# A change to a kernel

A Trainium2 kernel in raw Bass. Each change is traced through the code before it is run; then its result is given, and at the end why.

## The inputs

From the reference program:

~~~python
kernel_name = 'mk_vit_tower_d2_tok_img256_r4_139c4f'
~~~

The reference program's inputs, by name, type and shape:

~~~text
x: float32 [4, 64, 128, 64]
L0_tok_W: float32 [64, 1152]
L0_attn_q_weight: float32 [64, 64]
L0_ffn_route_id: int32 [64]
L0_ffn_Wi: float32 [128, 64]
L0_ffn_bi: float32 [128]
L0_ffn_Wr: float32 [2, 16, 128, 128]
L0_ffn_br: float32 [2, 16, 128]
L0_ffn_Ws: float32 [2, 1, 128, 128]
L0_ffn_bs: float32 [2, 1, 128]
L0_ffn_Wo: float32 [64, 128]
L0_ffn_bo: float32 [64]
L1_attn_A_real: float32 [64, 32]
L1_attn_A_imag: float32 [64, 32]
L1_attn_C_real: float32 [64, 32]
L1_attn_C_imag: float32 [64, 32]
L1_attn_D: float32 [64]
L1_ffn_router_w: float32 [8, 64]
L1_ffn_w1: float32 [8, 64, 64]
L1_ffn_b1: float32 [8, 64]
L1_ffn_w2: float32 [8, 64, 64]
L1_ffn_b2: float32 [8, 64]
~~~

## The kernel

This version passes the check below. Parts that the changes do not touch are left out, as marked.

~~~python
from contextlib import ExitStack
import math
import numpy as np
import concourse.bass as bass
from concourse import mybir
ALU = mybir.AluOpType
ACT = mybir.ActivationFunctionType
AX = mybir.AxisListType
F32 = mybir.dt.float32
BF16 = mybir.dt.bfloat16
I32 = mybir.dt.int32
ds = bass.ds
B, C, T_IN, V = 4, 64, 128, 64
D = 64
PATCH, STRIDE = 16, 8
NPATCH = T_IN // STRIDE
# ... lines 17 to 20 left out
L = V * NPATCH
P = 128
NT, NV = 4, 2
SLOTS = NT * NV
# ... lines 25 to 34 left out
SETS = RADIX // 2
# ... lines 36 to 40 left out
PC = 2 * D
POOL_G, VEC_G = 3, 10
EPS = 1e-5
# ... lines 44 to 101 left out
    cb, sb, cd, sd = c.copy(), s.copy(), c.copy(), s.copy()
# ... lines 103 to 142 left out
class Steps:
    def __init__(self, engine, sem):
        self.engine, self.sem, self.base, self.n = engine, sem, 0, 0
# ... lines 146 to 148 left out
    def wait(self):
        self.engine.wait_ge(self.sem, self.base + self.n)
    def seq(self, instruction):
        self.done(instruction)
        self.wait()
# ... lines 154 to 160 left out
def seq_of(ap, b):
    return ap[:, ds(b, 1)].rearrange("p x s d -> p (x s) d")
def small_of(ap, b):
    return ap[:, ds(b, 1)].rearrange("p x s -> p (x s)")
def over_last(ap, n):
    return ap.unsqueeze(2).to_broadcast([ap.shape[0], ap.shape[1], n])
def build_tower(nc, x, tok_w, q_w, route, wi, bi, wr, br, ws, bs, wo, bo, a_re, a_im, c_re, c_im, dvec,
                router_w, w1, b1, w2, b2, c_ident, c_dft, c_fwd, c_inv, c_phase, c_hilb, c_ramp, c_cols,
                c_off, c_quarter, c_first, c_sel, out, **taps):
    with ExitStack() as ctx:
        def sb(name, shape, dt=F32):
            return ctx.enter_context(nc.sbuf_tensor(name, shape, dt))
        def region(name, floats):
            return sb(name, [P, floats])
        def part(area, first, shape, dt=F32):
            floats = math.prod(shape[1:]) * mybir.dt.size(dt) // 4
            ap = area[0:shape[0], first:first + floats]
            if dt != F32:
                ap = ap.bitcast(dt)
            if len(shape) == 2:
                return ap
            names = ["x%d" % i for i in range(len(shape) - 1)]
            return ap.rearrange("p (%s) -> p %s" % (" ".join(names), " ".join(names)),
                                **dict(zip(names[1:], shape[2:])))
        def sem(name):
            return ctx.enter_context(nc.semaphore(name))
# ... lines 187 to 222 left out
        b2_f = sb("b2_f", [3 * MOE, D])
        b2_r = sb("b2_r", [3 * MOE, 2, D])
# ... lines 225 to 231 stand in the diff
        hilb = part(area, 0, [P, 3 * L])
        fwd = part(area, 3 * L, [P, NBLK, P])
        inv = part(area, 3 * L + NBLK * P, [P, NBLK, P])
        staged_odd = part(area, 0, [HID, GPB, HID + 1])
        area = region("area_g", GPB * (HID + 1))
# ... lines 237 to 239 left out
        gate_t = [part(area, i * L // 2, [3 * MOE, L], BF16) for i in range(2)]
        area = region("area_w", 4096)
# ... lines 242 to 245 left out
        even = part(area, 0, [P, SETS, PC])
# ... lines 247 to 250 left out
        result = [part(area, i * 512, [P, SLOTS, D]) for i in range(2)]
        area = region("area_t", LAYERS * (EXPERTS + 1) * (HID + 1))
        row_e = part(area, 0, [P, NS, P])
        table = part(area, 0, [HID, LAYERS, EXPERTS + 1, HID + 1])
        gelu = [part(area, i * L, [P, L]) for i in range(2)]
        gated = [part(area, (2 + i) * L, [P, L]) for i in range(2)]
        area = region("area_a", 4096)
        row_y = part(area, 0, [P, NS, P])
        att = [part(area, i * L, [P, L]) for i in range(4)]
        fly = part(area, 0, [P, 16, PC])
        xr = part(area, 16 * PC, [P, NX, PC])
        k_time = part(area, 28 * PC, [P, L // P, 1, D])
        area = region("area_b", 4096)
        par_raw = part(area, 0, [D, 4, 4, NS])
        row_z = part(area, 0, [P, NS, P])
# ... lines 266 to 271 stand in the diff
        col_e = part(area, NS * NCOL, [P, NS, NCOL])
        col_tab = part(area, 2 * NS * NCOL, [P, 2, NS, NCOL])
        col_z = part(area, 4 * NS * NCOL, [P, 2, NS, NCOL])
        q_s = [part(area, i * 3 * L // 2, [P, 3, L], BF16) for i in range(2)]
        q_rest = part(area, 3 * L, [P, L])
        u = part(area, 0, [P, L // P, 2, D])
        y_spec = part(area, 8 * PC, [P, SETS, 2, PC])
        z = part(area, 20 * PC, [P, SETS, 2, PC])
        sm_d, sm_p, sm_key, sm_c, *sm_one = [
            part(area, 32 * PC + i * 2 * SLOTS * MOE, [P, 2 * SLOTS, MOE]) for i in range(6)]
        area = region("area_q", 2 * L)
        s_im = part(area, 0, [P, 2 * L // P, D])
        s_re = part(area, L, [P, L // P, D])
        k_fm = part(area, L + L // 2, [P, NT * P])
        parts = [part(area, i * L, [P, SLOTS, 2, 2, D], BF16) for i in range(2)]
        area = region("area_f", 2 * NT * P)
        tok_fm = [part(area, i * NT * P, [P, NT * P]) for i in range(2)]
        pv_fm = [part(area, i * NT * P, [P, NT * P]) for i in range(2)]
        moe_fm = [part(area, i * NT * P, [P, NT * P]) for i in range(2)]
# ... lines 291 to 296 stand in the diff
        fm = [sb(f"fm{i}", [P, 2, L], BF16) for i in range(B)]
        dc = sb("dc", [1, D])
        centred = sb("centred", [P, SLOTS, D])
        ln_t = sb("ln", [P, B, SLOTS, D])
        ln = [ln_t[:, i] for i in range(B)]
        ln_rest = sb("ln_rest", [P, SLOTS, D])
# ... lines 303 to 306 left out
        sm_r = [sb(f"sm_r{i}", [P, 2 * SLOTS]) for i in range(5)]
        split = sb("split", [P, 2 * SLOTS, 3 * MOE], BF16)
# ... lines 309 to 314 left out
        acc_t = ctx.enter_context(nc.psum_tensor("acc", [P, 2, 512], F32))
        acc = [acc_t[:, i] for i in range(2)]
# ... lines 317 to 320 left out
        ve, ae, pe_s, ge = sem("dve_step"), sem("act_step"), sem("pe_step"), sem("pool_step")
        s = {n: sem(n) for n in (
            "weff_mm", "weff_ready", "tok_mm", "tok_copied", "tok_turned", "h_ready", "stats_ready",
# ... lines 324 to 330 stand in the diff
            "k_spec_ready", "k_mul_ready", "u_ready", "u_odd", "u_even", "u_dft", "u_prod", "y_ready", "z_mm",
# ... lines 332 to 341 stand in the diff
                     for w in range(first // PACK, (end - 1) // PACK + 1)}
# ... lines 343 to 349 left out
        def unit_staged(engine, unit):
            engine.wait_ge(s["staged_ready"], unit + 1)
            if unit >= 2:
                engine.wait_ge(s["staged_more"], unit - 1)
                engine.wait_ge(s["staged_act"], unit - 1)
# ... lines 355 to 361 stand in the diff
            sp.dma_start(ident[:], c_ident).then_inc(ld_tok, 16)
            sp.dma_start(dft[:], c_dft).then_inc(ld_tok, 16)
            sp.dma_start(tokw[:], tok_w.rearrange("(k o) (r c) -> (o r) k c", o=OSTACK, c=C)).then_inc(ld_tok, 16)
            def load_x(b, par):
                src = x[b].rearrange("c (n h q) v -> h c n (q v)", h=2, q=Q4)
                edge = x[b, :, T_IN - 1:T_IN, :]
                for hh in range(2):
# ... lines 369 to 371 left out
                    sp.dma_start(half[:, NPATCH], edge.to_broadcast([C, Q4, V])).then_inc(x_in[par], 16)
            for i, a in enumerate((a_re, a_im, c_re, c_im)):
                sp.dma_start(par_raw[:, i], a.unsqueeze(1).to_broadcast([D, 4, NS])).then_inc(ld_ssm, 16)
            for dst, src in ((ramp, c_ramp), (cols, c_cols), (off, c_off), (quarter, c_quarter)):
                sp.dma_start(dst[:], src).then_inc(ld_ssm, 16)
            load_x(0, 0)
            load_x(1, 1)
            for i in range(2):
                sp.dma_start(wq[i * D:(i + 1) * D], q_w.unsqueeze(1).to_broadcast([D, 2, D])).then_inc(ld_attn, 16)
# ... lines 381 to 392 left out
            sp.dma_start(bi_c[:], bi.unsqueeze(1)).then_inc(ld_ffn, 16)
            sp.dma_start(wo_raw[:], wo).then_inc(ld_ffn, 16)
            sp.dma_start(bo_b[:], bo.unsqueeze(0).to_broadcast([P, D])).then_inc(ld_ffn, 16)
            sp.dma_start(route_i[:], route.unsqueeze(0)).then_inc(ld_ffn, 16)
            sp.wait_ge(s["tok_mm"], B)
            for dst, src in ((hilb, c_hilb), (fwd, c_fwd), (inv, c_inv), (phase, c_phase)):
                sp.dma_start(dst[:], src).then_inc(ld_conv, 16)
            sp.dma_start(dc[:], dvec.unsqueeze(0)).then_inc(ld_conv, 16)
# ... lines 401 to 409 left out
            for b in range(B):
                sp.wait_ge(s["res_ready"], b + 3)
                dst = out[b].rearrange("(v t p) d -> p t v d", v=NV, t=NT)
                res = result[b % 2].rearrange("p (t v) d -> p t v d", v=NV)
                for v in range(NV):
                    sp.dma_start(dst[:, :, v], res[:, :, v]).then_inc(res_stored[b % 2], 16)
            for par in range(2):
                sp.wait_ge(res_stored[par], 16 * NV * B // 2)
        @block.tensor
        def _(pe):
# ... lines 420 to 475 left out
            def embedded_back(b):
                pe.wait_ge(s["tok_copied"], b + 3)
                pe.wait_ge(s["h_ready"], b + 1)
# ... lines 479 to 495 left out
            pe.wait_ge(s["h_ready"], B + 2)
# ... lines 497 to 501 left out
            pe.transpose(turn[1][:, 0:nb], b_raw[0:nb], ident[0:nb, 0:nb]).then_inc(s["wgt_turned"], 1)
            for g in range(LAYERS * EXPERTS // 8):
                if g == 0:
                    pe.wait_ge(s["s_ready"], 2)
                if g >= 2:
                    pe.wait_ge(s["wgt_ready"], g)
                for i in range(8):
                    last = pe.transpose(wide[g % 2][:, i * HID:(i + 1) * HID], wr_raw[:, g * 8 + i], ident[:])
                last.then_inc(s["wgt_turned"], 1)
# ... lines 511 to 520 left out
            pe.wait_ge(s["wgt_ready"], 1)
            transposes(turn[0], k_fm).then_inc(s["k_turned"], 1)
            pe.wait_ge(s["weights_split"], 1)
            pe.wait_ge(s["wgt_ready"], 1)
# ... lines 525 to 529 left out
            pe.transpose(acc[1][:, 16:16 + PAIRS], b1_raw[:], ident[0:PAIRS, 0:PAIRS]).then_inc(s["wgt_turned"], 1)
            pe.wait_ge(s["wgt_ready"], LAYERS * EXPERTS // 8 + 2)
# ... lines 532 to 546 left out
            def first_hidden(b):
# ... lines 548 to 550 left out
                last.then_inc(s["first_mm"], 1)
# ... lines 552 to 555 left out
            for b in range(B):
# ... lines 557 to 561 left out
                if b >= 2:
                    pe.wait_ge(s["h_ready"], B + b + 1)
# ... lines 564 to 588 left out
            def hidden(unit, relus):
                b, par = UNITS[unit][0], UNITS[unit][0] % 2
                pe.wait_ge(s["hid_relu"], relus)
                unit_staged(pe, unit)
                if unit < 2:
                    pe.wait_ge(s["att_ready"], 8 * B + 2)
                else:
                    pe.wait_ge(s["bias_added"], unit + 1)
                for g in range(GPB):
                    last = pe.matmul(wide[par][:, g * GTOK:(g + 1) * GTOK], staged[par][:, g, 0:HID],
                                     hid[par][:, g * GTOK:(g + 1) * GTOK], start=True, stop=True)
                last.then_inc(s["hid_mm"], 1)
            def ffn_out(b, relus):
                par = b % 2
                pe.wait_ge(s["hid_relu"], relus)
                for m in range(SLOTS):
                    k0 = (m % NV * NT + m // NV) * P
                    last = pe.matmul(acc[par][:, m * D:(m + 1) * D], hid[par][:, k0:k0 + P], wo_t[:], start=True, stop=True)
                last.then_inc(s["ffn_mm"], 1)
# ... lines 608 to 643 left out
            def down(b, qd):
                par = b % 2
                pe.wait_ge(s["gated_ready"], b * PAIRS + qd + 3)
# ... lines 647 to 658 left out
            def mixture(b):
                par = b % 2
                pe.wait_ge(s["gate_ready"], b + 1)
                for qd in range(PAIRS):
                    pe.wait_ge(s["gelu_ready"], b * PAIRS + qd + 1)
                    for v in range(NV):
                        last = in_parts(wide[0][:, v * 512:(v + 1) * 512], lambda i: w1_s[:, i, qd * P:(qd + 1) * P],
                                        lambda i: fm[b][:, i // 2, v * 512:(v + 1) * 512])
                    last.then_inc(s["up_mm"], 1)
                    pe.wait_ge(s["gated_ready"], b * PAIRS + qd + 2)
                    for v in range(NV):
                        last = pe.matmul(wide[1][:, v * 512:(v + 1) * 512], sel[:, qd, :],
                                         gate_t[par][:, v * 512:(v + 1) * 512], start=True, stop=True)
                    last.then_inc(s["gate_mm"], 1)
                    if qd == 0:
                        pe.wait_ge(s["res_ready"], b + 1)
                    else:
                        down(b, qd - 1)
                    if qd == 1 and b > 0:
                        mixture_back(b - 1)
                down(b, PAIRS - 1)
            hidden(0, 1)
            hidden(1, 2)
            pe.wait_ge(s["hid_relu"], 2)
            stack_tokens(B + 2, 0)
            hidden(2, 3)
            hidden(3, 4)
            pe.wait_ge(s["h_ready"], 2 * B + 1)
            ffn_out(0, 5)
            first_hidden(2)
            pe.wait_ge(s["h_ready"], 2 * B + 2)
            ffn_out(1, 6)
            pe.wait_ge(s["hid_relu"], 7)
            stack_tokens(B + 3, 1)
# ... lines 693 to 705 stand in the diff
            pe.wait_ge(s["z_copied"], SETS)
            forward(1)
# ... lines 708 to 712 left out
            pe.wait_ge(s["moe_bias_ready"], 1)
# ... lines 714 to 722 left out
        def _(act):
            step = Steps(act, ae)
            act.sem_inc(s["tok_copied"], 2)
            act.sem_inc(s["att_ready"], 2)
            act.sem_inc(s["gelu_ready"], 1)
# ... lines 728 to 744 left out
            act.activation(row_z[:], row_z[:], ACT.Sin, scale=-TURN).then_inc(s["sin_out"], 1)
            act.wait_ge(s["sin_in"], 2)
# ... lines 747 to 754 stand in the diff
                         ).then_inc(s["top_ready"], 1)
            def first_relu(b):
                act.wait_ge(s["first_mm"], b + 1)
# ... lines 758 to 765 left out
            n_im = 2 * L // P
            src = wide_t[:].rearrange("p x (y k) -> p (x y) k", k=512)[:, :, 0:16 * NTAB].rearrange(
                "p z (d e j) -> p e z d j", e=2, j=NTAB)
            for dst, j0, j1 in ((s_im, 0, n_im), (s_re, n_im, NTAB)):
                for dh in range(2):
                    to = dst.rearrange("p j (e z d) -> p e z d j", e=2, z=4)[:, dh]
# ... lines 772 to 776 left out
            top_parts(0, 0, ln[0], 2)
# ... lines 778 to 781 left out
            for b in range(B):
                for m in range(SLOTS):
# ... lines 784 to 806 left out
            def stage(unit):
                b, layer = UNITS[unit]
                act.wait_ge(s["bias_added"], unit + 1)
                stage_experts(act, act.copy, b, layer, VEC_G, GPB).then_inc(s["staged_act"], 1)
# ... lines 811 to 818 left out
            def gelus(b):
                for qd in range(PAIRS):
                    j = b * PAIRS + qd
                    act.wait_ge(s["up_mm"], j + 1)
                    act.wait_ge(s["gated_ready"], j + 1)
                    act.activation(gelu[qd % 2][:], wide[0], ACT.Gelu, bias=b1_t[:, qd:qd + 1]).then_inc(s["gelu_ready"], 1)
# ... lines 825 to 827 left out
            top_parts(B + 2, 0, ln[2], B + 4)
# ... lines 829 to 833 left out
            top_parts(B + 3, 1, ln[3], B + 5)
# ... lines 835 to 845 left out
            next_relu(6)
# ... lines 847 to 853 stand in the diff
            act.activation(sm_p, sm_d, ACT.Exp).then_inc(s["sm_exp"], 1)
# ... lines 855 to 861 stand in the diff
            act.activation(sm_p, sm_d, ACT.Exp).then_inc(s["sm_exp"], 1)
            gelus(1)
# ... lines 864 to 866 left out
        def _(dve):
            step = Steps(dve, ve)
            dve.sem_inc(s["h_ready"], 2)
            dve.sem_inc(s["pv_copied"], 2)
            dve.sem_inc(s["bias_added"], 2)
            dve.sem_inc(s["gated_ready"], 2)
            dve.sem_inc(s["stats_ready"], 1)
# ... lines 874 to 893 stand in the diff
                tt(f[1], src(1), src(7), ALU.subtract)
# ... lines 895 to 898 left out
                sst(f[6], f[4], 0.5, f[0], ALU.mult, ALU.add)
# ... lines 900 to 905 stand in the diff
                return sst(o[11], f[5], -COS30, f[7], ALU.mult, ALU.add)
            dve.wait_ge(s["par_turned"], 1)
            for dh in range(2):
                rows = slice(dh * 64, dh * 64 + 64)
# ... lines 910 to 918 left out
            step.seq(dve.tensor_tensor(row_y[:], ramp[:].unsqueeze(1).to_broadcast([P, NS, P]),
                                       over_last(turns[:], P), ALU.mult))
# ... lines 921 to 923 left out
            def by_col(i):
                return cols[:].unsqueeze(1).to_broadcast([P, NS, NCOL])
            dve.tensor_tensor(col_y[:], by_col(0), over_last(turns[:], NCOL), ALU.mult)
            step.seq(dve.tensor_tensor(col_e[:], by_col(0), over_last(lam[:], NCOL), ALU.mult))
            dve.sem_inc(s["tab_mul"], 1)
            for i in range(2):
                last = dve.tensor_tensor(col_tab[:, i], col_y[:], off[:, i].unsqueeze(1).to_broadcast([P, NS, NCOL]), ALU.add)
# ... lines 931 to 933 left out
            def embedded(b):
                dve.wait_ge(s["tok_turned"], b + 1)
                dve.tensor_copy(h[:, b], turn[b % 2].rearrange("p (s d) -> p s d", d=D)).then_inc(s["h_ready"], 1)
                dve.wait_ge(s["h_ready"], b + 3)
# ... lines 938 to 972 left out
            dve.wait_ge(s["wgt_turned"], 1)
            dve.tensor_tensor(base_t[:], turn[0][:, 0:2 * HID].rearrange("d (l h) -> d l h", l=LAYERS),
                              ident[:].unsqueeze(1).to_broadcast([P, LAYERS, P]), ALU.add)
            dve.tensor_copy(wi_f[:], turn[0][:, 256:256 + HID])
            dve.tensor_copy(wo_t[:], turn[0][:, 384:384 + D])
            dve.tensor_copy(b_t[:, 0:LAYERS * (EXPERTS + 1)], turn[1][:, 0:LAYERS * (EXPERTS + 1)]).then_inc(s["wgt_ready"], 1)
            dve.wait_ge(s["wgt_ready"], 1)
# ... lines 980 to 998 left out
            dve.tensor_copy(route_e[:], word).then_inc(s["route_ready"], 1)
            for g in range(LAYERS * EXPERTS // 8):
                layer, e0 = g // 2, (g % 2) * 8
                dve.wait_ge(s["wgt_turned"], g + 2)
                dve.tensor_tensor(table[:, layer, e0:e0 + 8, 0:HID], wide[g % 2].rearrange("d (e h) -> d e h", e=8),
                                  base_t[:, layer].unsqueeze(1).to_broadcast([P, 8, HID]), ALU.add).then_inc(s["wgt_ready"], 1)
            dve.wait_ge(s["k_turned"], 1)
            dve.wait_ge(s["s_ready"], 2)
            dve.tensor_tensor(k_time[:].rearrange("p (v t) x d -> p t v (x d)", v=NV),
                              turn[0].rearrange("p (t v d) -> p t v d", t=NT, v=NV),
# ... lines 1009 to 1016 stand in the diff
                step.seq(dve.tensor_tensor(ln_rest[:], src, parts[par][:, :, 0, 0], ALU.subtract))
                step.seq(dve.tensor_copy(parts[par][:, :, 0, 1], ln_rest[:]))
                dve.tensor_tensor(parts[par][:, :, 1, 1], ln_rest[:], parts[par][:, :, 0, 1],
                                  ALU.subtract).then_inc(s["parts_ready"], 1)
# ... lines 1021 to 1023 left out
            def query_parts(b):
                q = q_s[b % 2]
                low, high = slice(0, D), slice(D, P)
# ... lines 1027 to 1036 left out
            def residual(b):
                dve.wait_ge(s["pv_turned"], b + 1)
                hb = h[:, b]
                dve.tensor_tensor(hb, acc[b % 2].rearrange("p (s d) -> p s d", d=D), hb, ALU.add).then_inc(s["h_ready"], 1)
                dve.wait_ge(s["h_ready"], b + B + 3)
                stats(b, hb, 1)
            lower_parts(0, 0, ln[0], 2)
            copy_a(0, 0)
            dve.wait_ge(s["wgt_turned"], LAYERS * EXPERTS // 8 + 2)
            dve.tensor_copy(rw_f[:], acc[1][:, 0:MOE])
            dve.tensor_copy(b1_t[:], acc[1][:, 16:16 + PAIRS]).then_inc(s["wgt_ready"], 1)
# ... lines 1048 to 1061 left out
            def add_bias(unit):
# ... lines 1063 to 1065 left out
                dve.tensor_tensor(hid_in[par][:].rearrange("h (g t) -> h g t", g=GPB),
                                  wide[par].rearrange("h (g t) -> h g t", g=GPB),
                                  over_last(staged[par][:, :, HID], GTOK), ALU.add).then_inc(s["bias_added"], 1)
            def stage(unit):
                b, layer = UNITS[unit]
                dve.wait_ge(s["bias_added"], unit + 1)
                stage_experts(dve, dve.tensor_copy, b, layer, POOL_G, VEC_G).then_inc(s["staged_more"], 1)
            def ffn_residual(b):
                dve.wait_ge(s["ffn_mm"], b + 1)
                dve.wait_ge(s["bo_added"], b + 1)
                hb = h[:, b]
                dve.tensor_tensor(hb, acc[b % 2].rearrange("p (s d) -> p s d", d=D), hb, ALU.add).then_inc(s["h_ready"], 1)
                dve.wait_ge(s["h_ready"], b + 2 * B + 3)
                stats(b, hb, 2)
            def forward_odd(q):
                dve.wait_ge(s["ln_ready"], 2 * B + 2 * q + 3)
# ... lines 1082 to 1084 left out
            def products(q, residues):
                dve.wait_ge(s["u_dft"], q + 1)
                dve.wait_ge(s["k_mul_ready"], 1)
                for r in residues:
# ... lines 1089 to 1091 left out
                    for part_ in range(2):
                        dve.tensor_tensor(prod_a[r % 2][:, part_].rearrange("p (b d) -> p b d", b=2),
                                          src[:, part_ * PC:(part_ + 1) * PC].rearrange("p (b d) -> p b d", b=2),
                                          k_abd[:, r, part_].unsqueeze(1).to_broadcast([P, 2, D]), ALU.mult)
                    dve.tensor_tensor(prod_b[r % 2][:].rearrange("p c (b d) -> p (c b) d", b=2),
                                      src.rearrange("p (c b d) -> p (c b) d", c=2, b=2),
                                      k_abd[:, r, 2].unsqueeze(1).to_broadcast([P, 4, D]), ALU.mult).then_inc(s["u_prod"], 1)
            def inverse_odd(q):
                dve.wait_ge(s["z_copied"], (q + 1) * SETS)
# ... lines 1101 to 1108 stand in the diff
                step.seq(tt(f[3], zi[1], zi[5], ALU.subtract))
                sst(f[4], f[2], 0.5, zi[3], ALU.mult, ALU.add)
                step.seq(sst(f[5], f[0], 0.5, zr[3], ALU.mult, ALU.subtract))
                tt(odd[:, 0], f[0], zr[3], ALU.add)
                sst(odd[:, 1], f[1], COS30, f[4], ALU.mult, ALU.subtract)
                sst(odd[:, 2], f[3], -COS30, f[5], ALU.mult, ALU.add)
# ... lines 1115 to 1120 stand in the diff
                step.seq(dve.tensor_tensor(y_time[:, 6:8], even[:, 0:2], odd[:, 0:2], ALU.subtract))
                for par in range(2):
                    b = 2 * q + par
                    y = y_time.rearrange("p (v t) (b d) -> p t v b d", v=NV, b=2)[:, :, :, par]
                    h4 = h[:, b].rearrange("p (t v) d -> p t v d", v=NV)
                    dve.tensor_tensor(h4, h4, y, ALU.add).then_inc(s["h_ready"], 1)
                    dve.wait_ge(s["h_ready"], b + 3 * B + 3)
                    stats(b, h[:, b], 3)
            m1, m2, k1, tot, rec = (x_[:] for x_ in sm_r)
            def largest(src, top, one):
                weight = first_w[:].unsqueeze(1).to_broadcast([P, 2 * SLOTS, MOE])
                step.seq(dve.tensor_reduce(top, src, AX.X, ALU.max))
                step.seq(dve.tensor_tensor(sm_key, src, over_last(top, MOE), ALU.is_equal))
                step.seq(dve.tensor_tensor(sm_key, sm_key, weight, ALU.mult))
                step.seq(dve.tensor_reduce(k1, sm_key, AX.X, ALU.max))
                step.seq(dve.tensor_tensor(one, sm_key, over_last(k1, MOE), ALU.is_equal))
            def logits_less_max(q):
                dve.wait_ge(s["route_mm"], q + 1)
                logits = turn[0][:, 0:2 * SLOTS * MOE].rearrange("p (s e) -> p s e", e=MOE)
                step.seq(dve.tensor_reduce(m1, logits, AX.X, ALU.max))
                dve.tensor_tensor(sm_d, logits, over_last(m1, MOE), ALU.subtract).then_inc(s["sm_in"], 1)
            def probabilities(q):
# ... lines 1143 to 1145 left out
                step.seq(dve.tensor_tensor(sm_p, sm_p, over_last(rec, MOE), ALU.mult))
# ... lines 1147 to 1165 left out
            def gate_hidden(b, qd):
# ... lines 1167 to 1170 left out
                dve.tensor_tensor(gated[qd % 2][:], gelu[qd % 2][:], wide[1], ALU.mult).then_inc(s["gated_ready"], 1)
# ... lines 1172 to 1174 left out
            def result_of(b):
                dve.wait_ge(s["moe_turned"], b + 1)
                dve.wait_ge(s["bo_added"], b + B + 1)
                if b >= 2:
                    dve.wait_ge(res_stored[b % 2], 16 * NV * (b // 2))
                dve.tensor_tensor(result[b % 2][:], acc[b % 2].rearrange("p (s d) -> p s d", d=D), h[:, b],
                                  ALU.add).then_inc(s["res_ready"], 1)
            lower_parts(B + 2, 0, ln[2], B + 4)
# ... lines 1183 to 1187 left out
            lower_parts(B + 3, 1, ln[3], B + 5)
# ... lines 1189 to 1207 left out
            forward_odd(1)
            inverse_odd(0)
# ... lines 1210 to 1216 stand in the diff
            probabilities(0)
            top_two()
# ... lines 1219 to 1229 stand in the diff
                        probabilities(1)
                    if b == 1 and qd == 1:
                        top_two()
                    if b == 1 and qd == 2:
                        gates()
# ... lines 1235 to 1241 stand in the diff
                    gates_copied(2)
                    gates_copied(3)
            result_of(B - 1)
        @block.gpsimd
        def _(pool):
            step = Steps(pool, ge)
            pool.sem_inc(s["pv_step"], 4)
# ... lines 1249 to 1287 stand in the diff
                step.seq(pool.tensor_copy(dst[high, 2], dst[high, 0]))
                step.seq(tt(src, src, dst[:, 0], ALU.subtract))
                step.seq(pool.tensor_copy(dst[:, 1], src))
                tt(dst[low, 2], src[low], dst[low, 1], ALU.subtract).then_inc(s["weights_split"], 1)
# ... lines 1292 to 1296 left out
            split_weight(wq[:].rearrange("p c e -> p (c e)"), wq_s, 1)
# ... lines 1298 to 1309 stand in the diff
            for i, dst in enumerate((0, 2, 1)):
                step.wait()
                tt(k_mul[0][:], k_spec[:, :, 0], over_last(phase[:, 2 * i], D), ALU.mult)
                step.seq(tt(k_mul[1][:], k_spec[:, :, 1], over_last(phase[:, 2 * i + 1], D), ALU.mult))
                step.done(tt(k_abd[:, :, dst], k_mul[0][:], k_mul[1][:], ALU.add))
            step.wait()
            pool.sem_inc(s["k_mul_ready"], 1)
            pool.wait_ge(s["wgt_ready"], LAYERS * EXPERTS // 8 + 2)
# ... lines 1318 to 1325 left out
            pool.tensor_copy(b2_s[:, 2], b2_r[:, 1]).then_inc(s["moe_bias_ready"], 1)
            def stage(unit):
# ... lines 1328 to 1330 left out
                stage_experts(pool, pool.tensor_copy, b, layer, 0, POOL_G if unit >= 2 else GPB).then_inc(
# ... lines 1332 to 1349 stand in the diff
                if q:
                    pool.wait_ge(s["u_dft"], q)
                even_fly(lambda j: u[:, j].rearrange("p b d -> p (b d)"), xr, PC).then_inc(s["u_even"], 1)
            def spectrum_sums(q):
                for r in range(SETS):
# ... lines 1355 to 1358 left out
                    if r == 0:
                        step.seq(tt(y_spec[:, r, 0], a_[:, 0], b_[:, 1], ALU.subtract))
                        y0 = y_spec[0:1, 0, 0].rearrange("p (b d) -> p b d", b=2)
                        step.seq(tt(y0, y0, dc[:].unsqueeze(1).to_broadcast([1, 2, D]), ALU.add))
# ... lines 1363 to 1365 left out
            def inverse_even(q):
                pool.wait_ge(s["z_copied"], (q + 1) * SETS)
# ... lines 1368 to 1394 stand in the diff
            step.seq(pool.tensor_scalar(dc[:], dc[:], float(NFFT), 0.0, ALU.mult, ALU.add))
            pool.wait_ge(s["route_ready"], 1)
# ... lines 1397 to 1409 left out
            conv_tokens(2)
# ... lines 1411 to 1426 stand in the diff
    "x": "x", "L0_tok_W": "tok_w", "L0_attn_q_weight": "q_w", "L0_ffn_route_id": "route", "L0_ffn_Wi": "wi",
# ... lines 1428 to 1432 left out
def kernel(**inputs):
# ... lines 1434 to 1443 left out
    args["out"] = nc.dram_tensor("out_0", (B, L, D), F32, kind="ExternalOutput").ap()
# ... lines 1445 to 1447 left out
~~~

## The check

Each version is built for the chip and then run in the instruction-level simulator with its race detector on. The run must end, and the outputs must be finite and agree with the reference within bounds. A version can fail by a data race, a semaphore race, a deadlock, NaN or inf, wrong values, a read of memory that it has not written, or a refusal by the build. The simulator fills memory that was never written with NaN and refuses most reads of bytes that still belong to an earlier tile.

## Change 1, to the kernel above

~~~diff
--- before.py
+++ after.py
@@ -225,7 +225,6 @@
         b2_s = sb("b2_s", [3 * MOE, 3, D], BF16)
         first_w = sb("first_w", [P, MOE])
         sel = sb("sel", [3 * MOE, PAIRS, P], BF16)
-        minus_half = sb("minus_half", [P, SLOTS])
         area = region("area_x", 2 * (NPATCH + 1) * Q4 * V)
         x_one = (NPATCH + 1) * Q4 * V
         xs = [part(area, i * x_one, [P, NPATCH + 1, Q4, V]) for i in range(2)]
@@ -266,6 +265,7 @@
         beta = part(area, 0, [P, NS, P])
         hid = [part(area, i * L, [HID, L]) for i in range(2)]
         hid_in = [part(area, (2 + i) * L, [HID, L]) for i in range(2)]
+        vec_centred = part(area, L, [P, SLOTS, D])
         y_time = part(area, 0, [P, L // P, PC])
         area = region("area_s", 32 * PC + 6 * 2 * SLOTS * MOE)
         col_y = part(area, 0, [P, NS, NCOL])
@@ -291,6 +291,7 @@
         h = sb("h", [P, B, SLOTS, D])
         mean = sb("mean", [P, B, SLOTS])
         var = sb("var", [P, B, SLOTS])
+        minus_half = sb("minus_half", [P, 2, SLOTS])
         rstd = sb("rstd", [P, B, SLOTS])
         stat = sb("stat", [P, SLOTS, 6])
         st = [sb(f"st{i}", [P, SLOTS]) for i in range(5)]
@@ -324,7 +325,7 @@
             "ln_ready", "top_ready", "parts_ready", "ln_turned", "fm_a_ready", "fm_b_ready", "weights_split",
             "ident_ready", "q_top",
             "q_mm", "q_ready", "score_mm", "att_ready", "pv_step", "pv_mm", "pv_copied", "pv_turned",
-            "wgt_turned", "wgt_ready", "begun", "route_ready", "staged_ready", "bo_added",
+            "wgt_turned", "wgt_ready", "route_ready", "staged_ready", "bo_added",
             "hid_mm", "hid_relu", "bias_added", "ffn_mm", "staged_used",
             "par_turned", "tab_mul", "tab_ready", "exp_in", "exp_out", "sin_in", "sin_out",
             "s_mm", "s_ready", "hil_mm", "hil_copied", "k_turned", "k_ready", "k_fly", "k_dft",
@@ -332,10 +333,8 @@
             "z_copied", "even_ready", "route_mm", "sm_in", "sm_exp", "split_ready", "gate_turned",
             "gate_ready", "up_mm", "gelu_ready", "gate_mm", "gated_ready", "down_mm", "moe_copied",
             "moe_turned", "res_ready", "res_stored", "beta_ready", "alpha_ready", "small_turned",
-            "moe_bias_ready", "gate_step", "passed", "staged_more", "staged_act", "first_mm", "ln_copy_b")}
+            "moe_bias_ready", "gate_step", "staged_more", "staged_act", "first_mm", "moe_ln", "rstd_ready")}
         block = ctx.enter_context(nc.Block())
-        def stand_apart(engine):
-            engine.sem_inc(s["passed"], 1)
         def stage_experts(engine, copy, b, layer, first, end):
             words = {w: engine.value_load(route_e[0:1, b * (GPB // PACK) + w:b * (GPB // PACK) + w + 1], min_val=0,
                                           max_val=2 ** (ROUTE_BITS * PACK) - 1)
@@ -355,7 +354,7 @@
         wide_banks = [wide_t[:, r // 4, (r // 2 % 2) * 512 + (r % 2) * 256:(r // 2 % 2) * 512 + (r % 2) * 256 + 256]
                       for r in range(SETS)] + [wide_t[:, 1, 512:512 + 256]]
         turn_banks = [turn_t[:, r // 2, (r % 2) * 256:(r % 2) * 256 + 256] for r in range(4)] + [
-            acc_t[:, 0, i * 256:(i + 1) * 256] for i in range(2)]
+            acc_t[:, 1, i * 256:(i + 1) * 256] for i in range(2)]
         fwd_banks = [turn_banks, wide_banks]
         @block.sync
         def _(sp):
@@ -693,13 +692,12 @@
             first_hidden(3)
             hidden(4, 7)
             hidden(5, 8)
-            pe.wait_ge(s["h_ready"], 2 * B + 3)
+            hidden(6, 9)
+            pe.wait_ge(s["h_ready"], 2 * B + 4)
             forward(0)
-            hidden(6, 9)
             hidden(7, 10)
+            ffn_out(2, 11)
             pe.wait_ge(s["u_prod"], SETS)
-            ffn_out(2, 11)
-            pe.wait_ge(s["h_ready"], 2 * B + 4)
             ffn_out(3, 12)
             pe.wait_ge(s["bias_added"], 2 * B + 2)
             inverse(0)
@@ -747,8 +745,8 @@
             act.activation(col_tab[:], col_z[:], ACT.Sin, scale=-TURN).then_inc(s["sin_out"], 1)
             embedded_copy(2)
             embedded_copy(3)
-            def top_parts(n, par, src, ready):
-                act.wait_ge(s["ln_ready"], ready)
+            def top_parts(n, par, src, ready, of="ln_ready"):
+                act.wait_ge(s[of], ready)
                 if not isinstance(n, int) or n >= 2:
                     act.wait_ge(s["ln_turned"], n - 1)
                 act.copy(parts[par][:, :, :, 0], src.unsqueeze(2).to_broadcast([P, SLOTS, 2, D])
@@ -847,7 +845,7 @@
             next_relu(7)
             copy_z(0)
             for par in range(2):
-                top_parts(2 * B + par, par, ln[par], 3 * B + par + 2)
+                top_parts(2 * B + par, par, ln[par], par + 1, "moe_ln")
             for par in range(2):
                 copy_b(2 * B + par, par, par)
             act.wait_ge(s["sm_in"], 1)
@@ -855,7 +853,7 @@
             copy_z(1)
             gelus(0)
             for par in range(2):
-                top_parts(2 * B + 2 + par, par, ln[2 + par], 3 * B + par + 4)
+                top_parts(2 * B + 2 + par, par, ln[2 + par], par + 3, "moe_ln")
             for par in range(2):
                 copy_b(2 * B + 2 + par, par, 2 + par)
             act.wait_ge(s["sm_in"], 2)
@@ -874,20 +872,19 @@
             dve.sem_inc(s["res_ready"], 2)
             def stats(b, hb, stage):
                 dve.wait_ge(s["stats_ready"], b + stage * B + 1)
-                stand_apart(dve)
                 for m in range(SLOTS):
                     last = dve.bn_stats(stat[:, m, :], hb[:, m, :])
                 step.seq(last)
                 dve.tensor_tensor(st[0][:], stat[:, :, 1], stat[:, :, 4], ALU.add)
                 dve.tensor_tensor(st[1][:], stat[:, :, 1], stat[:, :, 4], ALU.subtract)
                 step.seq(dve.tensor_tensor(st[2][:], stat[:, :, 2], stat[:, :, 5], ALU.add))
-                dve.tensor_scalar(small_of(mean, b), st[0][:], 0.5, None, ALU.mult)
+                dve.tensor_scalar(mean[:, b], st[0][:], 0.5, None, ALU.mult)
                 step.seq(dve.tensor_tensor(st[3][:], st[1][:], st[1][:], ALU.mult))
                 step.seq(dve.scalar_tensor_tensor(st[4][:], st[3][:], D / 4.0, st[2][:], ALU.mult, ALU.add))
-                dve.tensor_scalar(small_of(var, b), st[4][:], 1.0 / D, EPS, ALU.mult, ALU.add).then_inc(s["stats_ready"], 1)
+                dve.tensor_scalar(var[:, b], st[4][:], 1.0 / D, EPS, ALU.mult, ALU.add).then_inc(s["stats_ready"], 1)
             STATS, PARTS = 4, 2
             def odd_fly(src, dst, n):
-                f = [fly[:, i, 0:n] for i in range(8)]
+                f = [fly[:, i, 0:n] for i in range(11)]
                 o = [dst[:, i, 0:n] for i in range(NX)]
                 tt, sst = dve.tensor_tensor, dve.scalar_tensor_tensor
                 tt(f[0], src(0), src(6), ALU.subtract)
@@ -900,6 +897,15 @@
                 tt(o[6], f[0], f[4], ALU.subtract)
                 tt(o[7], f[3], src(3), ALU.subtract)
                 step.seq(sst(f[7], f[3], 0.5, src(3), ALU.mult, ALU.add))
+                tt(f[8], src(0), src(6), ALU.add)
+                tt(f[9], src(1), src(7), ALU.add)
+                step.seq(tt(f[10], src(2), src(5), ALU.subtract))
+                tt(f[8], f[8], src(3), ALU.subtract)
+                step.seq(tt(f[9], f[9], src(4), ALU.subtract))
+                tt(o[5], f[9], f[10], ALU.add)
+                step.seq(tt(f[10], f[9], f[10], ALU.subtract))
+                tt(o[1], f[8], f[10], ALU.subtract)
+                sst(o[4], f[10], 0.5, f[8], ALU.mult, ALU.add)
                 sst(o[2], f[2], COS30, f[6], ALU.mult, ALU.add)
                 sst(o[3], f[5], COS30, f[7], ALU.mult, ALU.add)
                 sst(o[10], f[2], -COS30, f[6], ALU.mult, ALU.add)
@@ -1009,8 +1015,8 @@
                               s_re[:].rearrange("p (v t) d -> p t v d", v=NV), ALU.add).then_inc(s["k_ready"], 1)
             dve.wait_ge(s["k_ready"], 1)
             odd_fly(lambda j: k_time[:, j].rearrange("p x d -> p (x d)"), xr, D).then_inc(s["k_fly"], 1)
-            def lower_parts(n, par, src, ready):
-                dve.wait_ge(s["ln_ready"], ready)
+            def lower_parts(n, par, src, ready, of="ln_ready"):
+                dve.wait_ge(s[of], ready)
                 dve.wait_ge(s["top_ready"], n + 1)
                 if not isinstance(n, int) or n > 0:
                     dve.wait_ge(s["parts_ready"], n)
@@ -1101,8 +1107,18 @@
                 dve.wait_ge(s["u_odd"], 2)
                 zr = [z[:, r, 0] for r in range(SETS)]
                 zi = [z[:, r, 1] for r in range(SETS)]
-                f = [fly[:, i] for i in range(8)]
+                f = [fly[:, i] for i in range(11)]
                 tt, sst = dve.tensor_tensor, dve.scalar_tensor_tensor
+                sst(f[6], zr[4], -0.5, zr[0], ALU.mult, ALU.add)
+                step.seq(sst(f[7], zr[2], 0.5, zi[0], ALU.mult, ALU.subtract))
+                tt(f[8], f[6], zi[4], ALU.subtract)
+                tt(f[9], f[6], zi[4], ALU.add)
+                tt(f[10], f[7], zi[2], ALU.subtract)
+                step.seq(tt(f[5], f[7], zi[2], ALU.add))
+                tt(even[:, 1], f[8], f[10], ALU.add)
+                tt(even[:, 4], f[8], f[10], ALU.subtract)
+                tt(even[:, 2], f[9], f[5], ALU.subtract)
+                tt(even[:, 5], f[9], f[5], ALU.add)
                 tt(f[0], zr[1], zr[5], ALU.add)
                 tt(f[1], zr[1], zr[5], ALU.subtract)
                 tt(f[2], zi[1], zi[5], ALU.add)
@@ -1115,6 +1131,13 @@
                 tt(odd[:, 3], zi[3], f[2], ALU.subtract)
                 sst(odd[:, 4], f[3], -COS30, f[5], ALU.mult, ALU.subtract)
                 step.seq(sst(odd[:, 5], f[1], -COS30, f[4], ALU.mult, ALU.subtract))
+            def moe_tokens(b):
+                dve.wait_ge(s["stats_ready"], b + 3 * B + 2)
+                if b > 0:
+                    dve.wait_ge(s["moe_ln"], b)
+                step.seq(dve.tensor_tensor(vec_centred, h[:, b], over_last(mean[:, b], D), ALU.subtract))
+                dve.wait_ge(s["rstd_ready"], b // 2 + 1)
+                dve.tensor_tensor(ln[b], vec_centred, over_last(rstd[:, b], D), ALU.mult).then_inc(s["moe_ln"], 1)
             def combine(q):
                 dve.wait_ge(s["even_ready"], q + 1)
                 dve.tensor_tensor(y_time[:, 0:6], even, odd, ALU.add)
@@ -1210,7 +1233,8 @@
             combine(0)
             products(1, range(SETS))
             for par in range(2):
-                lower_parts(2 * B + par, par, ln[par], 3 * B + par + 2)
+                moe_tokens(par)
+                lower_parts(2 * B + par, par, ln[par], par + 1, "moe_ln")
                 copy_a(2 * B + par, par, par)
             dve.wait_ge(ld_moe, 16 * 11)
             logits_less_max(0)
@@ -1219,11 +1243,13 @@
             gates()
             gates_copied(0)
             gates_copied(1)
-            inverse_odd(1)
-            combine(1)
             for b in range(B):
                 for qd in range(PAIRS):
                     gate_hidden(b, qd)
+                    if b == 0 and qd == 0:
+                        inverse_odd(1)
+                    if b == 0 and qd == 1:
+                        combine(1)
                     if b > 0 and qd == 1:
                         result_of(b - 1)
                     if b == 1 and qd == 0:
@@ -1235,7 +1261,8 @@
                 mixture_copied(b)
                 if b == 0:
                     for par in range(2):
-                        lower_parts(2 * B + 2 + par, par, ln[2 + par], 3 * B + par + 4)
+                        moe_tokens(2 + par)
+                        lower_parts(2 * B + 2 + par, par, ln[2 + par], par + 3, "moe_ln")
                         copy_a(2 * B + 2 + par, par, 2 + par)
                     logits_less_max(1)
                 if b == 1:
@@ -1249,39 +1276,26 @@
             pool.sem_inc(s["down_mm"], 2)
             pool.sem_inc(s["ln_ready"], 1)
             tt = pool.tensor_tensor
-            pool.memset(minus_half[:], -0.5).then_inc(s["begun"], 1)
-            pool.wait_ge(s["begun"], 1)
-            def normalise(index, b, dst, waits):
+            step.seq(pool.memset(minus_half[:], -0.5))
+            def normalise(index, b, dst):
                 pool.wait_ge(s["stats_ready"], index + 2)
-                stand_apart(pool)
-                tt(small_of(rstd, b), small_of(var, b), minus_half[:], ALU.pow)
                 pool.wait_ge(s["ln_ready"], index + 1)
-                stand_apart(pool)
-                step.seq(tt(centred[:], seq_of(h, b), over_last(small_of(mean, b), D), ALU.subtract))
-                waits()
-                stand_apart(pool)
-                return tt(dst, centred[:], over_last(small_of(rstd, b), D), ALU.mult)
+                tt(rstd[:, b], var[:, b], minus_half[:, 0], ALU.pow)
+                step.seq(tt(centred[:], h[:, b], over_last(mean[:, b], D), ALU.subtract))
+                return tt(dst, centred[:], over_last(rstd[:, b], D), ALU.mult)
             def even_fly(src, dst, n):
-                f = [fly[:, 8 + i, 0:n] for i in range(8)]
+                f = [fly[:, 11 + i, 0:n] for i in range(5)]
                 o = [dst[:, i, 0:n] for i in range(NX)]
                 tt(f[0], src(0), src(6), ALU.add)
                 step.seq(tt(f[1], src(1), src(7), ALU.add))
                 tt(f[2], f[0], src(3), ALU.add)
                 tt(f[3], f[1], src(4), ALU.add)
-                tt(f[4], src(2), src(5), ALU.add)
-                tt(f[5], f[0], src(3), ALU.subtract)
-                tt(f[6], f[1], src(4), ALU.subtract)
-                step.seq(tt(f[7], src(2), src(5), ALU.subtract))
-                tt(f[0], f[3], f[4], ALU.add)
+                step.seq(tt(f[4], src(2), src(5), ALU.add))
+                step.seq(tt(f[0], f[3], f[4], ALU.add))
                 tt(o[9], f[3], f[4], ALU.subtract)
-                tt(o[5], f[6], f[7], ALU.add)
-                step.seq(tt(f[1], f[6], f[7], ALU.subtract))
                 tt(o[0], f[2], f[0], ALU.add)
-                tt(o[1], f[5], f[1], ALU.subtract)
-                pool.tensor_scalar(f[3], f[0], -0.5, 0.0, ALU.mult, ALU.add)
-                step.seq(pool.tensor_scalar(f[4], f[1], 0.5, 0.0, ALU.mult, ALU.add))
-                tt(o[8], f[3], f[2], ALU.add)
-                return tt(o[4], f[4], f[5], ALU.add)
+                step.seq(pool.tensor_scalar(f[1], f[0], -0.5, 0.0, ALU.mult, ALU.add))
+                return tt(o[8], f[1], f[2], ALU.add)
             def split_weight(src, dst, count):
                 low, high = slice(0, D), slice(D, P)
                 step.seq(pool.tensor_copy(dst[:, 0], src))
@@ -1298,12 +1312,12 @@
             pool.wait_ge(s["tab_mul"], 1)
             tt(row_e[:], ramp[:].unsqueeze(1).to_broadcast([P, NS, P]), over_last(lam[:], P), ALU.mult).then_inc(s["exp_in"], 1)
             for b in range(2):
-                normalise(b, b, ln[b], lambda: None).then_inc(s["ln_ready"], 1)
+                normalise(b, b, ln[b]).then_inc(s["ln_ready"], 1)
             pool.wait_ge(s["exp_out"], 2)
             pool.wait_ge(s["sin_out"], 1)
             tt(beta[:], row_z[:], row_e[:], ALU.mult).then_inc(s["beta_ready"], 1)
             for b in range(2, B):
-                normalise(b, b, ln[b], lambda: None).then_inc(s["ln_ready"], 1)
+                normalise(b, b, ln[b]).then_inc(s["ln_ready"], 1)
             pool.wait_ge(s["k_ready"], 1)
             even_fly(lambda j: k_time[:, j].rearrange("p x d -> p (x d)"), xr, D).then_inc(s["k_fly"], 1)
             pool.wait_ge(s["k_spec_ready"], 1)
@@ -1332,18 +1346,18 @@
                     s["staged_ready"], 1)
             def ffn_tokens(b):
                 pool.wait_ge(s["pv_copied"], b + 3)
-                normalise(b + B, b, ln[b], lambda: None).then_inc(s["ln_ready"], 1)
+                normalise(b + B, b, ln[b]).then_inc(s["ln_ready"], 1)
                 tt(h[:, b], h[:, b], bo_b[:].unsqueeze(1).to_broadcast([P, SLOTS, D]), ALU.add).then_inc(s["bo_added"], 1)
             def conv_tokens(b):
                 ub = u[:, :, b % 2].rearrange("p (v t) d -> p v t d", v=NV)
                 pool.wait_ge(s["stats_ready"], b + 2 * B + 2)
-                tt(small_of(rstd, b), small_of(var, b), minus_half[:], ALU.pow)
+                tt(rstd[:, b], var[:, b], minus_half[:, 0], ALU.pow)
                 pool.wait_ge(s["ln_ready"], b + 2 * B + 1)
-                step.seq(tt(centred[:], h[:, b], over_last(small_of(mean, b), D), ALU.subtract))
+                step.seq(tt(centred[:], h[:, b], over_last(mean[:, b], D), ALU.subtract))
                 if b >= 2:
                     pool.wait_ge(s["u_odd"], 1)
                     pool.wait_ge(s["u_even"], 1)
-                r4 = small_of(rstd, b).rearrange("p (t v) -> p v t", v=NV).unsqueeze(3).to_broadcast([P, NV, NT, D])
+                r4 = rstd[:, b].rearrange("p (t v) -> p v t", v=NV).unsqueeze(3).to_broadcast([P, NV, NT, D])
                 tt(ub, centred[:].rearrange("p (t v) d -> p v t d", v=NV), r4, ALU.mult).then_inc(s["ln_ready"], 1)
             def forward_even(q):
                 pool.wait_ge(s["ln_ready"], 2 * B + 2 * q + 3)
@@ -1368,27 +1382,15 @@
                 pool.wait_ge(s["u_even"], 2)
                 if q:
                     pool.wait_ge(s["even_ready"], q)
-                z0, z6 = z[:, 0, 0], z[:, 0, 1]
-                z2r, z2i, z4r, z4i = z[:, 2, 0], z[:, 2, 1], z[:, 4, 0], z[:, 4, 1]
-                f = [fly[:, 8 + i] for i in range(8)]
-                tt(f[0], z0, z4r, ALU.add)
-                tt(f[3], z2r, z6, ALU.add)
-                pool.tensor_scalar(f[1], z4r, -0.5, 0.0, ALU.mult, ALU.add)
-                step.seq(pool.tensor_scalar(f[4], z2r, 0.5, 0.0, ALU.mult, ALU.add))
-                tt(f[2], f[1], z0, ALU.add)
-                step.seq(tt(f[5], f[4], z6, ALU.subtract))
-                tt(f[1], f[2], z4i, ALU.subtract)
-                tt(f[6], f[2], z4i, ALU.add)
-                tt(f[4], f[5], z2i, ALU.subtract)
-                step.seq(tt(f[7], f[5], z2i, ALU.add))
-                tt(even[:, 0], f[0], f[3], ALU.add)
-                tt(even[:, 3], f[0], f[3], ALU.subtract)
-                tt(even[:, 1], f[1], f[4], ALU.add)
-                tt(even[:, 4], f[1], f[4], ALU.subtract)
-                tt(even[:, 2], f[6], f[7], ALU.subtract)
-                tt(even[:, 5], f[6], f[7], ALU.add).then_inc(s["even_ready"], 1)
-            def moe_tokens(b):
-                normalise(b + 3 * B, b, ln[b], lambda: None).then_inc(s["ln_ready"], 1)
+                f = [fly[:, 14 + i] for i in range(2)]
+                tt(f[0], z[:, 0, 0], z[:, 4, 0], ALU.add)
+                step.seq(tt(f[1], z[:, 2, 0], z[:, 0, 1], ALU.add))
+                tt(even[:, 0], f[0], f[1], ALU.add)
+                tt(even[:, 3], f[0], f[1], ALU.subtract).then_inc(s["even_ready"], 1)
+            def moe_deviations(q):
+                pair = slice(2 * q, 2 * q + 2)
+                pool.wait_ge(s["stats_ready"], 3 * B + 2 * q + 3)
+                tt(rstd[:, pair], var[:, pair], minus_half[:], ALU.pow).then_inc(s["rstd_ready"], 1)
             def moe_residual(b):
                 tt(h[:, b], h[:, b], ln[b], ALU.add).then_inc(s["bo_added"], 1)
             pool.wait_ge(ld_conv, 16 * 5)
@@ -1411,16 +1413,14 @@
             conv_tokens(3)
             forward_even(1)
             inverse_even(0)
-            moe_tokens(0)
-            moe_tokens(1)
+            moe_deviations(0)
             spectrum_sums(1)
-            pool.wait_ge(s["ln_ready"], 3 * B + 3)
+            pool.wait_ge(s["moe_ln"], 2)
             moe_residual(0)
             moe_residual(1)
             inverse_even(1)
-            moe_tokens(2)
-            moe_tokens(3)
-            pool.wait_ge(s["ln_ready"], 4 * B + 1)
+            moe_deviations(1)
+            pool.wait_ge(s["moe_ln"], B)
             moe_residual(2)
             moe_residual(3)
 _INS = {
~~~

### Trace

1. The diff, in order.
- `minus_half` becomes [P, 2, SLOTS] and moves in the allocation order. `vec_centred` is new at float L of `area_b`.
- Semaphores `begun`, `passed` and `ln_copy_b` go, with `stand_apart`. `moe_ln` and `rstd_ready` come in.
- The last two `turn_banks` move from acc bank 0 to acc bank 1.
- PE: `hidden(6, 9)` goes before `forward(0)`, whose wait becomes 2B+4. `ffn_out(2, 11)` goes before the `u_prod` wait.
- ACT and DVE: the MoE `top_parts` and `lower_parts` wait on `moe_ln`.
- DVE: `odd_fly` takes over outputs 1, 4 and 5. `inverse_odd` takes over `even` 1, 2, 4 and 5. `moe_tokens` is new here. `inverse_odd(1)` and `combine(1)` move into the mixture loop.
- Pool: `normalise` is shortened, `even_fly` uses slots 11..15, `inverse_even` uses slots 14 and 15, and `moe_deviations` is new.

2. Space. `minus_half` grows by 8 floats per partition and `vec_centred` lies inside a region. L = 64*16 = 1024, so `vec_centred` is floats 1024..1535 of a 4096-float area. The growth is small and no sum is needed.

3. Does `vec_centred` overwrite live data? `y_time` is 0..1023, disjoint from it. `hid[1]` is 1024..2047 and is last read by `ffn_out(3, 12)`. DVE's `ffn_residual(3)` waits `ffn_mm` >= 4, and `inverse_odd(0)` waits `z_copied` >= 6, which follows `inverse(0)`, issued after that matmul. The Trainium skill's TensorE page says matmuls complete in program order. Closed.

4. acc banks. `h_ready` starts at 2 and gains B each from embedding, attention and FFN. 2B+4 therefore means `ffn_residual(1)` has read acc[1], so `forward(0)` may write there. `ffn_out(2)` writes acc[0], which `ffn_residual(0)` has already read (2B+3). `ffn_out(3)` writes acc[1] after `pe.wait_ge(s["u_prod"], SETS)`, when the products have read it. The swap is consistent.

5. PE order. `hidden(6, 9)` needs relu 9, which is `next_relu(4)`, and `bias_added` >= 7, which is `add_bias(4)`. `forward(0)` now stands behind these. The DVE order in lines 1189 to 1207 is left out, so whether `products(0)` precedes `add_bias(4)` cannot be read. No cycle appears in the printed lines. `hidden(6)` writes wide and `forward(0)` writes turn and acc[1], so the two do not share banks.

6. MoE counts. `moe_ln` starts at 0. `moe_tokens(b)` waits `stats_ready` >= b+3B+2, which its own `stats(b, ..., 3)` produces from the initial 1. It then waits `rstd_ready` >= b//2+1. `moe_deviations(0)` waits 3B+3 (stats of batch 1) and `moe_deviations(1)` waits 3B+5 (batch 3). Totals are `rstd_ready` 2 and `moe_ln` 4. `top_parts` waits 1, 2, 3 and 4, and Pool waits 2 and B. All counts meet.

7. Is there a cycle between DVE and Pool? DVE runs `combine(0)`, `products(1)`, `moe_tokens(0)`. Pool runs `inverse_even(0)`, `moe_deviations(0)`, `spectrum_sums(1)`. The deviations need only `combine(0)`. Later `combine(1)`, at b=0 qd=1, waits `even_ready` 2. That comes from `inverse_even(1)`, behind `moe_ln` >= 2, which DVE passed earlier, and `z_copied` 12, which ACT passes before `gelus(0)`. `moe_tokens(2)` comes after `combine(1)`. No cycle.

8. Who else touches `ln[b]`, `h[b]` and `rstd`? DVE writes `ln[0]` after `lower_parts` for index B waited `top_ready` >= B+1, so ACT's read is over. `moe_residual` writes h only after `moe_ln` >= 2, past DVE's read. `rstd[:, 2:4]` was last read by `conv_tokens(3)`, and `forward_even(1)` waits `ln_ready` >= 2B+5 = 13, which is that increment. Closed.

9. Moving `inverse_odd(1)` behind `gate_hidden(0, 0)`. The gate step uses `gated` and `gelu` in `area_t`. The inverse uses `z` in `area_s`, `fly` in `area_a` and `even` in `area_w`, with `odd` not printed. `result_of(0)` comes only at b=1. No overlap is visible.

10. `inverse_odd` arithmetic. f6 = z0 - z4r/2, f7 = z2r/2 - z6, f8 and f9 = f6 -/+ z4i, f10 and f5 = f7 -/+ z2i. The four outputs match the removed Pool lines. The later rewrite of `f[5]` has `step.seq(tt(f[3], ...))` between it and the reads by `even[:, 2]` and `even[:, 5]`. Closed. Pool's `even[:, 0]` and `even[:, 3]` in trip 1 follow `stats_ready` 3B+3, after `combine(0)` read them.

11. `fly` split. DVE uses slots 0..10, `even_fly` 11..15, and `inverse_even` 14 and 15 after `u_even` >= 2. They are disjoint. In `even_fly`, `f[0]` is rewritten after the `step.seq` on `f[4]`, past its readers, and `f[1]` likewise.

12. `odd_fly`, new block. f8 = s0+s6, f9 = s1+s7, f10 = s2-s5, then a wait. f8 -= s3, f9 -= s4, then a wait. Then:
`tt(o[5], f[9], f[10], ALU.add)`
`step.seq(tt(f[10], f[9], f[10], ALU.subtract))`
The first reads `f[10]` and the second overwrites it. Is there a wait between them? None: `step.seq` waits only after its own instruction, and `tt(o[5], ...)` increments nothing. The removed Pool form wrote the difference to `f[1]`, away from `f[6]` and `f[7]`, so it had no such overlap.

13. Does same-engine write-after-read need ordering? The printed code pays for it throughout. `stats` waits its own `stats_ready`, seeded with 1. `lower_parts` waits its own `parts_ready` before reusing `ln_rest`. `moe_tokens` waits `moe_ln` before reusing `vec_centred`. The `k_mul` loop opens with `step.wait()`. On silicon the DVE queue is FIFO, and the Trainium skill's VectorE page denies that the pipeline drain is a fence for a same-engine read after write. It does not say the reverse case is ordered. With no semaphore edge, a detector that works from completions sees the read and the write of `f[10]` as concurrent. The values would likely still be right.

14. The rest. The `odd_fly` values match: o5 = f9+f10, o1 = f8-(f9-f10), o4 = (f9-f10)/2+f8. The memset of `minus_half` is followed by a wait. `normalise` has its `pow` covered by the wait after `centred`.

15. Weighing. The counts, banks and deadlock paths close, apart from the DVE order in left-out lines. One fault is met on every schedule: the unguarded overwrite of `f[10]` in `odd_fly`, first reached in the kernel-spectrum call on `k_time`. The forecast is a data race there. The doubt is whether the detector orders a read and a following write on one engine.

Verdict before the run: it fails with a data race (chance of passing: 36 in 100).

### Result

The version passed the check.

## Why change 1 passed

A near version failed with a data race:

~~~text
RaceCondition: Single-core race (core 0)
WRITE(area_a) without proper synchronization with prior op READ(area_a) which is Pool instruction #178, but this WRITE is only synchronized with Pool instructions through #169.
Prior Instruction I-5279 :  PL TensorScalarPtr out=[dt.float32@area_a_set+1536:[[4096, 128], [1, 128]]] in=[dt.float32@area_a_set+1408:[[4096, 128], [1, 128]], -0.5, 0] op0=AluOpType.mult reverse0=False op1=AluOpType.add reverse1=False apply_transpose=False is_tensor_scalar_addr=False is_scalar_tensor_tensor=False is_tensor_tensor_scan=False negate_second_output=False  update:S[pool_step]++1
[cut]
~~~

From that version to this one:

~~~diff
--- before.py
+++ after.py
@@ -1108,5 +1108,5 @@
                 zr = [z[:, r, 0] for r in range(SETS)]
                 zi = [z[:, r, 1] for r in range(SETS)]
-                f = [fly[:, i] for i in range(12)]
+                f = [fly[:, i] for i in range(11)]
                 tt, sst = dve.tensor_tensor, dve.scalar_tensor_tensor
                 sst(f[6], zr[4], -0.5, zr[0], ALU.mult, ALU.add)
@@ -1115,9 +1115,9 @@
                 tt(f[9], f[6], zi[4], ALU.add)
                 tt(f[10], f[7], zi[2], ALU.subtract)
-                step.seq(tt(f[11], f[7], zi[2], ALU.add))
+                step.seq(tt(f[5], f[7], zi[2], ALU.add))
                 tt(even[:, 1], f[8], f[10], ALU.add)
                 tt(even[:, 4], f[8], f[10], ALU.subtract)
-                tt(even[:, 2], f[9], f[11], ALU.subtract)
-                tt(even[:, 5], f[9], f[11], ALU.add)
+                tt(even[:, 2], f[9], f[5], ALU.subtract)
+                tt(even[:, 5], f[9], f[5], ALU.add)
                 tt(f[0], zr[1], zr[5], ALU.add)
                 tt(f[1], zr[1], zr[5], ALU.subtract)
~~~

The riskiest place is `fly`, the scratch that DVE and Pool share in `area_a`. Pool's `even_fly` now takes `fly[:, 11 + i, 0:n]` for five slots. DVE's `inverse_odd` takes `f = [fly[:, i] for i in range(11)]` and waits for `u_odd`, never for `u_even`. So `inverse_odd(0)` may run beside Pool's `forward_even(1)`. This is safe because DVE stays in slots 0 to 10, and `step.seq(tt(f[5], f[7], zi[2], ALU.add))` reuses a slot that only DVE touches.

The near version wrote `f[11]` there. PC is 128, so the message's input at 1408 is slot 11 and its output at 1536 is slot 12. That is Pool's `pool.tensor_scalar(f[1], f[0], -0.5, 0.0, ALU.mult, ALU.add)`, the ninth compute instruction of `even_fly`. The message does not print the writer. Only the `f[11]` write and its two reads differ in the passing version, apart from the length of the slot list, so the writer is DVE's `f[11]`. Counting back nine from #178 gives #169, which fits the last multiply of `conv_tokens(3)`, the one `forward_odd(1)` waits for with `ln_ready` at 13.

The rule comes from the message: a write needs a wait that covers the other engine's earlier read. The Trainium skill's architecture overview agrees that engines synchronise only through semaphores. Harm on a chip is plausible, not run.

The trace in hindsight. Step 12 read the code correctly: no wait stands between `tt(o[5], f[9], f[10], ALU.add)` and `step.seq(tt(f[10], f[9], f[10], ALU.subtract))`. Step 13 went wrong in taking that pair as a race, and step 15 built the verdict on it. Step 13 took the existing waits as proof that this pair needs one. Those waits show what the kernel does, so they prove nothing about this case. The stale data that the Trainium skill's VectorE page measured is for a read after a write; it does not report a write overtaking an earlier read, and the TensorE page calls the VectorE queue strict FIFO. The run shows that the checker accepts this pair.

Step 11 had the deciding fact, the split of slots 0 to 10 from 11 to 15. It did not note that `inverse_odd` has no `u_even` wait, so that the split alone separates it from `forward_even(1)`. Recounting steps 6 and 8 gives the same semaphore totals.

To carry over. When a change redistributes slots of a scratch shared by two engines, list each engine's slot range per function and find the wait for every overlap.
